# A change to a kernel

A Trainium2 kernel in raw Bass. Each change is traced through the code before it is run; then its result is given, and at the end why.

## The inputs

From the reference program:

~~~python
kernel_name = 'mk_seq_preln_d1_jaxref_r4_ec02d0'
~~~

The reference program's inputs, by name, type and shape:

~~~text
L0_attn_x: float32 [8, 1024, 256]
L0_attn_w_qkv: float32 [768, 256]
L0_attn_w_out: float32 [256, 256]
L0_attn_b_out: float32 [256]
L0_ffn_norm1_w: float32 [256]
L0_ffn_norm2_w: float32 [256]
L0_ffn_Wq: float32 [256, 256]
L0_ffn_Wdkv: float32 [128, 256]
L0_ffn_Wuk: float32 [256, 128]
L0_ffn_Wuv: float32 [256, 128]
L0_ffn_Wo: float32 [256, 256]
L0_ffn_ln_g: float32 [128]
L0_ffn_ln_b: float32 [128]
L0_ffn_gate_w: float32 [4, 256]
L0_ffn_gate_b: float32 [4]
L0_ffn_W1: float32 [4, 1024, 256]
L0_ffn_b1: float32 [4, 1024]
L0_ffn_W2: float32 [4, 256, 1024]
L0_ffn_b2: float32 [4, 256]
~~~

## The kernel

This version passes the check below. Parts that the changes do not touch are left out, as marked.

~~~python
from contextlib import ExitStack
import concourse.bass as bass
from concourse import mybir
P = 128
D = 256
HEADS, HD = 16, 16
LAT = 128
EXPERTS, HID = 4, 1024
B, T = 8, 1024
TT = T // P
DC = D // P
HC = HID // P
HALF = 512
GROUP = 4
GROUPS = HEADS // GROUP
VC = P // GROUP
PARTS = 3
TERMS = [(0, 0), (1, 0), (2, 0), (0, 1), (1, 1), (0, 2)]
STACK = len(TERMS) * HD
SCALE = 1.0 / 4.0
MASKED = -1e30
SLOTS = 3
UNROLL = 17
TILES = -(-(B * TT + EXPERTS - 1) // UNROLL) * UNROLL
GATHERED = 4
F32 = mybir.dt.float32
I32 = mybir.dt.int32
U32 = mybir.dt.uint32
BF16 = mybir.dt.bfloat16
ALU = mybir.AluOpType
ACT = mybir.ActivationFunctionType
AX_X = mybir.AxisListType.X
ROOT_GUESS = 0x5F3759DF
STEPS = []
for _h in range(2):
    for _kb in range(4 * _h + 4):
        _lo = max(_kb * P, _h * HALF)
        STEPS.append((_h, _kb, _lo, (_h + 1) * HALF - _lo))
NSTEP = len(STEPS)
NALL = GROUPS * NSTEP
UNITS = [("q", 0), ("k", 0), ("q", 1), ("k", 1)]
BEHIND = {0: [0, 1, 2, 3], 1: [0, 2, 1, 3]}
def closes(s):
    i = s % NSTEP
    return i == NSTEP - 1 or STEPS[i + 1][0] != STEPS[i][0]
def project_first(q):
    items = [(0, ("getx", q)), (0, ("table", 0, q)), (9, ("stat", 0, 0, q)), (10, ("stat", 0, 1, q)), (10, ("root", 0, q)),
             (11, ("norm", 0, 0, q)), (12, ("norm", 0, 1, q)), (13, ("turn", "xt0", 0, q)),
             (14, ("turn", "xt0", 1, q))]
    for n, u in enumerate(BEHIND[0]):
        at = (20, 24, 32, 36)[n]
        items += [(at, ("proj", 0, u, q)), (at + 1, ("split", 0, u, 0, 0, q)), (at + 1, ("swap", 0, u, q)),
                  (at + 1, ("sine", 0, u, q)), (at + 2, ("split", 0, u, 0, 1, q)), (at + 2, ("cosine", 0, u, q)),
                  (at + 2, ("split", 0, u, 1, 0, q)), (at + 3, ("parts", 0, u, 0, q)), (at + 3, ("split", 0, u, 1, 1, q)),
                  (at + 4, ("parts", 0, u, 1, q))]
    items += [(41, ("v", 0, 0, q)), (43, ("v", 0, 1, q))]
    return sorted(items, key=lambda x: x[0])
def project_second(q):
    items = [(0, ("turn", "yt0", 0, q)), (0, ("turn", "yt0", 1, q)), (1, ("table", 1, q)),
             (13, ("residual", q)), (15, ("op", 0, 0, q)), (15, ("op", 0, 1, q)),
             (16, ("stat", 1, 0, q)), (17, ("stat", 1, 1, q)), (18, ("root", 1, q)),
             (19, ("root", 4, q)), (20, ("norm", 1, 0, q)), (21, ("norm", 1, 1, q)),
             (22, ("turn", "xt1", 0, q)), (22, ("turn", "xt1", 1, q)), (23, ("lat", q)), (24, ("stat", 3, 0, q)),
             (24, ("stat", 3, 1, q)), (25, ("root", 3, q)), (26, ("norm", 3, 1, q)),
             (27, ("turn", "lt", 0, q)), (33, ("v", 1, 0, q)), (34, ("v", 1, 1, q))]
    for at, u in ((23, 0), (26, 2), (28, 1), (31, 3)):
        items += [(at, ("proj", 1, u, q)), (at + 1, ("swap", 1, u, q)), (at + 1, ("sine", 1, u, q)),
                  (at + 2, ("cosine", 1, u, q)), (at + 2, ("split", 1, u, 1, 0, q)), (at + 3, ("split", 1, u, 1, 1, q)),
                  (at + 4, ("parts", 1, u, 1, q))]
    return sorted(items, key=lambda x: x[0])
def finish(q):
    return [(1, ("turn", "yt1", 0, q)), (1, ("turn", "yt1", 1, q)), (2, ("op", 1, 0, q)), (2, ("op", 1, 1, q)),
            (3, ("stat", 2, 0, q)), (3, ("stat", 2, 1, q)), (4, ("root", 2, q)),
            (5, ("norm", 2, 0, q)), (6, ("norm", 2, 1, q)), (6, ("sum", q)), (7, ("turn", "xt2", 0, q)),
            (7, ("turn", "xt2", 1, q)), (8, ("gate", q)), (9, ("pick", q)), (10, ("oht", q)), (11, ("b2", 0, q)),
            (11, ("b2", 1, q)), (12, ("rows", q))]
LARGE = ()
def spread(own, others):
    items, done = [], 0
    for n, item in enumerate(own):
        upto = (n + 1) * len(others) // len(own)
        now = others[done:upto]
        if now and now[0][0] in LARGE:
            items.append(("begin", now[0]))
        items += [item] + now
        done = upto
    return items
def attention(a, q, beside):
    items = []
    beside = list(beside)
    for s in range(NALL):
        g, i = divmod(s, NSTEP)
        half = STEPS[i][0]
        own = [("num", a, s, pair, q) for pair in range(2)]
        if a == 0:
            per = 16 // (4 * half + 4)
            at = per * (i - 4 * half)
            own += [("den", a, g, n % GROUP, 4 * half + n // GROUP, q) for n in range(at, at + per)]
        if s >= 1:
            own.append(("pv", a, s - 1, q))
        if s >= 2 and closes(s - 2):
            own.append(("ot", a, (s - 2) // NSTEP, STEPS[(s - 2) % NSTEP][0], q))
        now = []
        while beside and beside[0][0] <= s:
            now.append(beside.pop(0)[1])
        items += spread(own, now)
    items += [("pv", a, NALL - 1, q), ("ot", a, GROUPS - 1, 1, q)]
    return items + [x for _, x in beside]
def maxima(g, q, at):
    return ([(at + n // 5, ("max", 1, g, n // TT, n % TT, q)) for n in range(GROUP * TT)]
            + [(at + 7, ("mx", 1, g, q)), (at + 7, ("maxrow", g, q))])
def merged(*lists):
    return sorted((x for items in lists for x in items), key=lambda x: x[0])
def second_attention(q, others):
    beside = [(0, ("group", 1, 1, q)), (NSTEP, ("group", 1, 2, q)), (2 * NSTEP, ("group", 1, 3, q))]
    for g in range(1, GROUPS):
        beside += maxima(g, q, NSTEP * (g - 1) + 2)
    return attention(1, q, merged(beside, others))
def items_of_start():
    alone = lambda part: [x for _, x in part]
    return (alone(project_first(0)) + [("group", 0, 0, 0)]
            + attention(0, 0, [(0, ("group", 0, 1, 0)), (NSTEP, ("group", 0, 2, 0)), (2 * NSTEP, ("group", 0, 3, 0))])
            + alone(project_first(1)) + [("group", 0, 0, 1)])
def items_of_loop():
    groups = [(0, ("group", 0, 1, 1)), (NSTEP, ("group", 0, 2, 1)), (2 * NSTEP, ("group", 0, 3, 1)),
              (3 * NSTEP, ("group", 1, 0, 0))]
    return (attention(0, 1, merged(finish(-1), project_second(0), groups, maxima(0, 0, 3 * NSTEP + 3)))
            + second_attention(0, merged(project_first(2), [(3 * NSTEP, ("group", 0, 0, 2))])))
def items_of_end():
    alone = lambda part: [x for _, x in part]
    return (alone(merged(finish(-1), project_second(0))) + [("group", 1, 0, 0)] + alone(maxima(0, 0, 0))
            + second_attention(0, []) + alone(finish(0)))
class Plan:
    USE_SLOT = ("turn", "proj", "swap", "v", "num", "den", "max", "op", "lat", "gate", "oht", "b2")
    def __init__(self, items):
        self.items = items
        self.first_of = {}
        def number(test):
            return {x: n for n, x in enumerate(x for x in items if test(x))}
        self.begun = {x[1] for x in items if x[0] == "begin"}
        uses = [x[1] if x[0] == "begin" else x for x in items if x not in self.begun]
        self.slot = {x: n for n, x in enumerate(x for x in uses if x[0] in self.USE_SLOT)}
        self.bank = number(lambda x: x[0] in ("ot", "mx"))
        self.pv = number(lambda x: x[0] == "pv")
        self.half = number(lambda x: x[0] == "pv" and closes(x[2]))
        self.unit = number(lambda x: x[0] == "proj")
        self.swap = number(lambda x: x[0] == "swap")
        self.cosine = number(lambda x: x[0] == "cosine")
        self.job = number(lambda x: x[0] == "split" and x[4] == 1)
        self.root = number(lambda x: x[0] == "root")
        self.normed = number(lambda x: x[0] == "norm" and x[2] == 1)
        self.pick = number(lambda x: x[0] == "pick")
        self.mx = number(lambda x: x[0] == "mx")
        self.getx = number(lambda x: x[0] == "getx")
        self.residual = number(lambda x: x[0] == "residual")
        self.table = number(lambda x: x[0] == "table")
        self.rows = number(lambda x: x[0] == "rows")
        self.at = {x: n for n, x in enumerate(items)}
        self.stacked, self.maxed, count, mcount = {}, {}, [0, 0], [0, 0]
        for x in items:
            if x[0] == "group":
                count[x[2] % 2] += 18 if x[1] == 0 else 9
                self.stacked[x[1:]] = count[x[2] % 2]
            if x[0] == "maxrow":
                mcount[x[1] % 2] += 1
                self.maxed[x[1:]] = mcount[x[1] % 2]
        self.stack_total, self.max_total = count, mcount
    def job_of(self, a, u, rotated, q):
        return self.job.get(("split", a, u, rotated, 1, q))
    def last_before(self, kind_test, item):
        n = self.at[item]
        found = [x for x in self.items[:n] if kind_test(x)]
        return found[-1] if found else None
def build(nc, x, wqkv, wout, bout, norms, wq, wdkv, wuk, wuv, wo, lnp, gate, gate_b, w1, b1, w2, b2,
          cos, sin, perm, ident_f, ident_b, mask_b, before, starts, tile_ids, token_ids, no_token, zero_row, zeros, out):
    rows = nc.dram_tensor("rows", ((B + 1) * T + 1, 2 * D), F32, kind="Internal").ap()
    chosen = nc.dram_tensor("chosen", (B + 1, P, TT, EXPERTS), F32, kind="Internal").ap()
    build_sequences(nc, x, wqkv, wout, bout, norms, wq, wdkv, wuk, wuv, wo, lnp, gate, gate_b, b2,
                    cos, sin, perm, ident_f, ident_b, mask_b, zeros, rows, chosen)
    build_experts(nc, rows, chosen, norms, w1, b1, w2, ident_f, before, starts, tile_ids, token_ids, no_token,
                  zero_row, out)
def build_sequences(nc, x, wqkv, wout, bout, norms, wq, wdkv, wuk, wuv, wo, lnp, gate, gate_b, b2,
                    cos, sin, perm, ident_f, ident_b, mask_b, zeros, rows, chosen):
    scratch = nc.dram_tensor("head_parts", (6, HEADS, PARTS, HD, T), BF16, kind="Internal").ap()
    max_scratch = nc.dram_tensor("max_parts", (2, PARTS, GROUP, T), BF16, kind="Internal").ap()
    with ExitStack() as ctx:
        def sb(name, shape, dt=F32):
            return ctx.enter_context(nc.sbuf_tensor(name, shape, dt))
        def sem(name):
            return ctx.enter_context(nc.semaphore(name))
        slots = [ctx.enter_context(nc.psum_tensor(f"slot{i}", [P, 2 * HALF], F32)) for i in range(SLOTS)]
        o_bank = ctx.enter_context(nc.psum_tensor("o_bank", [P, HALF], F32))
        t_bank = ctx.enter_context(nc.psum_tensor("t_bank", [P, HALF], F32))
        wqkv_sb = sb("wqkv_sb", [P, DC, 3 * D])
        wout_sb = sb("wout_sb", [P, DC, D])
        wq_sb = sb("wq_sb", [P, DC, D])
        wdkv_sb = sb("wdkv_sb", [P, DC, LAT])
        wuk_sb = sb("wuk_sb", [P, D])
        wuv_sb = sb("wuv_sb", [P, D])
        wo_sb = sb("wo_sb", [P, DC, D])
        gate_sb = sb("gate_sb", [P, DC, EXPERTS])
        bout_sb = sb("bout_sb", [P, D])
        gate_b_sb = sb("gate_b_sb", [P, EXPERTS])
        norms_sb = sb("norms_sb", [P, 2, DC])
        ln_sb = sb("ln_sb", [P, 2])
        b2_sb = sb("b2_sb", [EXPERTS, D])
        perm_sb = sb("perm_sb", [P, 2, P])
        idf = sb("idf", [P, P])
        idb = sb("idb", [P, P], BF16)
        mask_sb = sb("mask_sb", [P, 2, P], BF16)
        table_sb = sb("table_sb", [P, 2, T])
        xs = sb("xs", [P, TT, D])
        y0 = sb("y0", [P, TT, D])
        xn = sb("xn", [P, TT, D])
        zs = sb("zs", [P, TT, D])
        xt = sb("xt", [P, DC, T])
        tmp = sb("tmp", [P, 4 * T])
        qs = [tmp[:, 0:T], tmp[:, T:2 * T]]
        y0t = tmp[:, 0:DC * T].rearrange("p (c n) -> p c n", c=DC)
        cosq = tmp[:, 2 * T:3 * T]
        rot = tmp[:, 3 * T:4 * T]
        rest = sb("rest", [P, T])
        parts = sb("parts", [P, 2, PARTS, T], BF16)
        vs = [sb(f"vs{a}", [P, TT, HEADS, HD + 1]) for a in range(2)]
        plain = sb("plain", [P, 2, 2, GROUP * T], BF16)
        turned = sb("turned", [P, 2, 2, GROUP * T], BF16)
        xin = plain[:, 0, 0, :].bitcast(F32).rearrange("p (t d) -> p t d", t=TT)
        prob = sb("prob", [P, 2, GROUP * HALF])
        o_sb = sb("o_sb", [P, 2, HALF])
        sums = sb("sums", [P, TT, HEADS])
        recip = sb("recip", [P, 16])
        stats = sb("stats", [P, TT, 6])
        mv = sb("mv", [P, TT, 2])
        t8 = sb("t8", [P, 6, TT])
        xn_flat = xn[:].rearrange("p t d -> p (t d)")
        latn, latt = xn_flat[:, 0:T], xn_flat[:, T:2 * T]
        maxes = sb("maxes", [P, GROUP * TT])
        mrow = sb("mrow", [GROUP * TT, 2, P])
        mpart = sb("mpart", [GROUP * TT, PARTS, P], BF16)
        logits = sb("logits", [P, TT, EXPERTS])
        top = sb("top", [P, TT])
        onehot = sb("onehot", [P, TT, EXPERTS])
        oht = rest[0:EXPERTS, :]
        s_const = sem("s_const")
        values_padded = sem("values_padded")
        ones_written = sem("ones_written")
        slot_filled = [sem(f"slot_filled{i}") for i in range(SLOTS)]
        slot_drained = [sem(f"slot_drained{i}") for i in range(SLOTS)]
        v_step = sem("v_step")
        x_landed = sem("x_landed")
        residual_landed = sem("residual_landed")
        table_landed = sem("table_landed")
        normed = sem("normed")
        bias_added = sem("bias_added")
        cos_done = sem("cos_done")
        rot_done = sem("rot_done")
        split_done = sem("split_done")
        onehot_ready = sem("onehot_ready")
        parts_out = [sem(f"parts_out{i}") for i in range(2)]
        stack_in = [sem(f"stack_in{i}") for i in range(2)]
        pv_done = sem("pv_done")
        o_drained = sem("o_drained")
        t_filled = sem("t_filled")
        t_drained = sem("t_drained")
        max_split = sem("max_split")
        max_out = sem("max_out")
        max_in = [sem(f"max_in{i}") for i in range(2)]
        rows_out = sem("rows_out")
        in_loop = ([v_step, x_landed, residual_landed, table_landed, normed, bias_added,
                    cos_done, rot_done, split_done, onehot_ready, pv_done, o_drained, t_filled, t_drained,
                    max_split, max_out, rows_out] + slot_filled + slot_drained + parts_out + stack_in + max_in)
        consts = [(wqkv_sb, wqkv), (wout_sb, wout), (wq_sb, wq), (wdkv_sb, wdkv), (wuk_sb, wuk), (wuv_sb, wuv),
                  (wo_sb, wo), (gate_sb, gate), (bout_sb, bout), (gate_b_sb, gate_b), (norms_sb, norms),
                  (ln_sb, lnp), (b2_sb, b2), (perm_sb, perm), (idf, ident_f), (idb, ident_b), (mask_sb, mask_b),
                  (xs, zeros), (xn, zeros), (zs, zeros)]
        with nc.Block(no_gpsimd_drain=True) as block:
            @block.sync
            def _(sp):
                for dst, src in consts:
                    sp.dma_start(dst[:], src).then_inc(s_const, 16)
                sp.wait_ge(s_const, 16 * len(consts))
            @block.vector
            def _(dve):
                for a in range(2):
                    nc.vector.memset(vs[a][:, :, :, HD:HD + 1], 1.0).then_inc(values_padded, 1)
                nc.vector.memset(o_bank[:], 0.0).then_inc(values_padded, 1)
                dve.wait_ge(values_padded, 3)
            @block.gpsimd
            def _(pool):
                for par in range(2):
                    nc.gpsimd.memset(turned[STACK:STACK + PARTS, par, 1, :], 1.0).then_inc(ones_written, 1)
                pool.wait_ge(ones_written, 2)
        def run(items, b):
            plan = Plan(items)
            def filled(eng, key):
                n = plan.slot[key]
                eng.wait_ge(slot_filled[n % SLOTS], n // SLOTS + 1)
                return slots[n % SLOTS]
            def wait_drained(eng, key):
                n = plan.slot[key]
                eng.wait_ge(slot_drained[n % SLOTS], n // SLOTS + 1)
            def drained(key):
                return slot_drained[plan.slot[key] % SLOTS]
            def wait_normed(eng, which, q):
                eng.wait_ge(normed, plan.normed[("norm", which, 1, q)] + 1)
            def x_of(q):
                return x[bass.ds(b + q, 1)].rearrange("b (t p) d -> p (b t) d", p=P)
            def unit_before(n):
                return next(k for k, m in plan.unit.items() if m == n - 2)
            with nc.Block(no_gpsimd_drain=True) as block:
                @block.sync
                def _(sp):
                    def load_stack(dst, row, g, side, par):
                        h0 = GROUP * g
                        at = 0
                        for term in ([[0, 1, 2], [0, 1], [0]] if side == 0 else [[0], [0], [0], [1], [1], [2]]):
                            n = len(term) * HD
                            src = scratch[row, h0:h0 + GROUP, term[0]:term[-1] + 1].rearrange("h t d n -> (t d) h n")
                            sp.dma_start(dst[at:at + n, :].rearrange("p (h n) -> p h n", h=GROUP),
                                         src).then_inc(stack_in[par], 16)
                            at += n
                    out_count = [0, 0]
                    for item in items:
# ... lines 324 to 349 left out
                        elif kind == "group":
                            a, g = item[1:3]
                            par = g % 2
                            prior = plan.last_before(lambda k: k[0] == "pv" and k[2] // NSTEP % 2 == par
                                                     and k[2] % NSTEP == NSTEP - 2, item)
                            if prior:
                                sp.wait_ge(pv_done, plan.pv[prior] + 1)
# ... lines 357 to 367 left out
                        elif kind == "maxrow":
# ... lines 369 to 375 left out
                            sp.wait_ge(max_out, 16 * PARTS * (n + 1))
                            sp.dma_start(turned[STACK:STACK + PARTS, par, 0, :].rearrange("p (h n) -> p h n", h=GROUP),
                                         max_scratch[par]).then_inc(max_in[par], 16)
                        elif kind == "rows":
# ... lines 380 to 405 left out
                def _(pe):
                    def take(key):
                        n = plan.slot[key]
                        if n >= SLOTS:
                            pe.wait_ge(slot_drained[n % SLOTS], n // SLOTS)
                        return slots[n % SLOTS]
                    def give(key, ins):
                        ins.then_inc(slot_filled[plan.slot[key] % SLOTS], 1)
                    def part_of(key, part, n):
                        if key not in plan.begun:
                            return range(n)
                        return range(n // 2) if part == 0 else range(n // 2, n)
                    def turn(key, part):
                        what, c, q = key[1:]
# ... lines 420 to 424 left out
                        elif what == "lt":
                            wait_normed(pe, 3, q)
                            src = lambda t: latn[:, t * P:(t + 1) * P]
                        else:
                            if what == "xt1":
                                wait_normed(pe, 1, q)
                            elif what == "xt2":
                                wait_normed(pe, 2, q)
                            else:
                                last_ot = plan.last_before(lambda k: k[0] == "ot" and k[1] == 1, key)
                                if last_ot:
# ... lines 436 to 442 left out
                    def project(key, part):
                        a, u, q = key[1:]
                        tensor, blk = UNITS[u]
                        if a == 1 and tensor == "k":
                            wait_drained(pe, ("turn", "lt", 0, q))
                        else:
                            for c in range(DC):
                                wait_drained(pe, ("turn", f"xt{a}", c, q))
                        slot = take(key)
                        for half in part_of(key, part, 2):
# ... lines 453 to 455 left out
                            elif a == 1:
                                pairs = [(wq_sb[:, c, blk * P:(blk + 1) * P], xt[:, c, cols]) for c in range(DC)]
                            else:
                                at = (tensor == "k") * D + blk * P
                                pairs = [(wqkv_sb[:, c, at:at + P], xt[:, c, cols]) for c in range(DC)]
                            for c, (w, r) in enumerate(pairs):
                                last = nc.tensor.matmul(slot[:, cols], w, r, start=c == 0, stop=c == len(pairs) - 1)
                        if part:
                            give(key, last)
                    def swap(key):
                        a, u, q = key[1:]
                        wait_drained(pe, ("proj", a, u, q))
                        slot = take(key)
                        for half in range(2):
                            cols = slice(half * HALF, (half + 1) * HALF)
                            last = nc.tensor.matmul(slot[:, cols], perm_sb[:, a, :], qs[plan.swap[key] % 2][:, cols],
                                                    start=True, stop=True)
                        give(key, last)
                    def token_rows(key, part, l, w, width):
                        slot = take(key)
                        per = 2 * HALF // width
                        first = per * key[-2] if isinstance(key[-2], int) else 0
                        for i in part_of(key, part, per):
                            n = len(w)
                            for c in range(n):
                                last = nc.tensor.matmul(slot[:, i * width:(i + 1) * width], l(c, first + i), w[c],
                                                        start=c == 0, stop=c == n - 1)
                        if part:
                            give(key, last)
                    def channels(c, t):
                        return xt[:, c, t * P:(t + 1) * P]
                    def head(buf, par, side, j, rows_):
                        return buf[0:rows_, par, side, j * T:(j + 1) * T]
                    for item in items:
# ... lines 490 to 499 left out
                        elif kind == "v":
                            if item[1] == 0:
                                token_rows(item, part, channels, [wqkv_sb[:, c, 2 * D:3 * D] for c in range(DC)], D)
                            else:
                                wait_drained(pe, ("turn", "lt", 0, q))
                                token_rows(item, part, lambda c, t: latt[:, t * P:(t + 1) * P], [wuv_sb[:]], D)
                        elif kind == "op":
# ... lines 507 to 509 left out
                            if a == 0:
                                token_rows(item, part, lambda c, t: y0t[:, c, t * P:(t + 1) * P],
                                           [wout_sb[:, c, :] for c in range(DC)], D)
                            else:
                                token_rows(item, part, channels, [wo_sb[:, c, :] for c in range(DC)], D)
                        elif kind == "lat":
# ... lines 516 to 533 left out
                        elif kind == "b2":
                            wait_drained(pe, ("oht", q))
                            token_rows(item, part, lambda c, t: oht[:, t * P:(t + 1) * P], [b2_sb[:]], D)
                        elif kind == "num":
                            a, s, pair = item[1:4]
                            g, i = divmod(s, NSTEP)
                            half, kb, lo, w = STEPS[i]
                            diagonal = lo == kb * P
                            rows_ = STACK + PARTS * a
                            if i == 0 and pair == 0:
                                if a == 0 and (a, g, q) in plan.stacked:
                                    pe.wait_ge(stack_in[g % 2], 16 * plan.stacked[(a, g, q)])
# ... lines 546 to 552 left out
                            for k in range(2):
                                j = 2 * pair + k
                                dst = slot[:, k * HALF:k * HALF + w]
                                last = nc.tensor.matmul(
# ... lines 557 to 561 left out
                            give(item, last)
                        elif kind == "den":
                            g, j, qb = item[2:5]
                            slot = take(item)
# ... lines 566 to 570 left out
                        elif kind == "max":
# ... lines 572 to 576 left out
                            lhs = head(turned, g % 2, 0, j, STACK)[:, qb * P:(qb + 1) * P]
                            for at in range(0, w, HALF):
                                end = min(at + HALF, w)
                                nc.tensor.matmul(slot[:, at:end], lhs, head(turned, g % 2, 1, j, STACK)[:, at:end],
                                                 start=True, stop=end < w)
                            last = nc.tensor.matmul(slot[:, w - P:w], idb[:], mask_sb[:, 1, :], start=False, stop=True)
                            give(item, last)
                        elif kind == "pv":
                            a, s = item[1:3]
                            g, i = divmod(s, NSTEP)
                            half, kb, lo, w = STEPS[i]
                            for pair in range(2):
                                wait_drained(pe, ("num", a, s, pair, q))
                            n = sum(m < plan.pv[item] for m in (plan.pv[k] for k in plan.half))
                            if kb == 0 and n >= 1:
                                pe.wait_ge(o_drained, n)
                            for j in range(GROUP):
                                last = nc.tensor.matmul(
                                    o_bank[32 * j:32 * j + HD + 1, lo - half * HALF:HALF],
                                    vs[a][:, kb, GROUP * g + j, :],
                                    prob[:, plan.pv[item] % 2, j * HALF:j * HALF + w],
                                    start=kb == 0, stop=closes(s), tile_position=(0, 32 * j))
                            last.then_inc(pv_done, 1)
                        elif kind == "ot":
                            a, g, half = item[1:4]
                            n = plan.half[("pv", a, NSTEP * g + (3 if half == 0 else NSTEP - 1), q)]
                            pe.wait_ge(o_drained, n + 1)
                            if plan.bank[item] >= 1:
# ... lines 605 to 609 left out
                        elif kind == "mx":
                            wait_drained(pe, ("max", 1, item[2], GROUP - 1, TT - 1, q))
                            if plan.bank[item] >= 1:
                                pe.wait_ge(t_drained, plan.bank[item])
                            nc.tensor.transpose(t_bank[0:GROUP * TT, 0:P], maxes[:, :], idf[:]).then_inc(t_filled, 1)
                @block.scalar
                def _(act):
                    for item in items:
# ... lines 618 to 631 left out
                        elif kind == "v" and item[1] == 0:
                            h = item[2]
                            slot = filled(act, item)
                            nc.scalar.activation(vs[0][:, 4 * h:4 * h + 4, :, 0:HD],
                                                 slot[:].rearrange("p (t h d) -> p t h d", t=4, h=HEADS),
                                                 ACT.Copy).then_inc(drained(item), 1)
                        elif kind == "num":
                            s, pair = item[2:4]
                            w = STEPS[s % NSTEP][3]
                            n = plan.pv[("pv", item[1], s, q)]
                            if pair == 0 and n >= 2:
                                act.wait_ge(pv_done, n - 1)
                            slot = filled(act, item)
                            dst = prob[:, n % 2, 2 * pair * HALF:(2 * pair + 2) * HALF]
                            nc.scalar.activation(dst.rearrange("p (h n) -> p h n", h=2)[:, :, 0:w],
                                                 slot[:].rearrange("p (h n) -> p h n", h=2)[:, :, 0:w],
                                                 ACT.Exp, scale=SCALE).then_inc(drained(item), 1)
                        elif kind == "den":
                            g, j, qb = item[2:5]
                            slot = filled(act, item)
                            h = GROUP * g + j
                            nc.scalar.activation(slot[:], slot[:], ACT.Exp, scale=SCALE,
                                                 accum_out=sums[:, qb, h:h + 1]).then_inc(drained(item), 1)
# ... lines 655 to 671 left out
                def _(dve):
                    steps = [0]
                    def link(ins):
                        steps[0] += 1
                        ins.then_inc(v_step, 1)
                        dve.wait_ge(v_step, steps[0])
                    def token_stats(which, part, q):
                        if which == 0 and part == 0:
                            dve.wait_ge(x_landed, 16 * (plan.getx[("getx", q)] + 1))
                        src = {0: lambda t: xin[:, t, :], 1: lambda t: xs[:, t, :], 2: lambda t: zs[:, t, :],
                               3: lambda t: latn[:, t * P:(t + 1) * P]}[which]
                        for t in range(4 * part, 4 * part + 4):
                            ins = nc.vector.bn_stats(stats[:, t, :], src(t))
                        link(ins)
                        for t in range(4 * part, 4 * part + 4):
                            ins = nc.vector.bn_aggr(mv[:, t, :], stats[:, t, :])
                        link(ins)
                    def root(item):
                        which = item[1]
                        eps = 1e-6 if which in (2, 4) else 1e-5
                        if which == 4:
                            link(nc.vector.tensor_tensor(t8[:, 3, :], mv[:, :, 1], t8[:, 2, :], ALU.mult))
                            link(nc.vector.tensor_tensor(t8[:, 3, :], t8[:, 3, :], t8[:, 2, :], ALU.mult))
                            src = t8[:, 3, :]
                        elif which == 2:
                            link(nc.vector.tensor_tensor(t8[:, 3, :], mv[:, :, 0], mv[:, :, 0], ALU.mult))
                            link(nc.vector.tensor_tensor(t8[:, 3, :], t8[:, 3, :], mv[:, :, 1], ALU.add))
                            src = t8[:, 3, :]
                        else:
                            src = mv[:, :, 1]
                        dst = t8[:, 4 if which in (2, 4) else 2, :]
                        a, h = t8[:, 0, :], t8[:, 5, :]
                        link(nc.vector.tensor_scalar(a, src, eps, None, ALU.add))
# ... lines 705 to 714 left out
                    def norm(item):
# ... lines 716 to 730 left out
                        elif which == 2:
                            for t in tiles:
                                ins = nc.vector.tensor_scalar(xn[:, t, :], zs[:, t, :], t8[:, 4, t:t + 1], None, ALU.mult)
                        else:
                            for t in range(TT):
                                ins = nc.vector.tensor_scalar(latn[:, t * P:(t + 1) * P], latn[:, t * P:(t + 1) * P],
                                                              mv[:, t, 0:1], t8[:, 2, t:t + 1], ALU.subtract, ALU.mult)
                        if part == 1:
                            ins.then_inc(normed, 1)
                            wait_normed(dve, which, q)
                        else:
                            link(ins)
                    def split(item):
# ... lines 744 to 746 left out
                        par = job % 2
                        src = rot if rotated else qs[n % 2]
                        if not second:
                            if not rotated:
# ... lines 751 to 754 left out
                            link(nc.vector.tensor_tensor(rest[:], src, parts[:, par, 0, :], ALU.subtract))
                        else:
                            link(nc.vector.tensor_copy(parts[:, par, 1, :], rest[:]))
                            nc.vector.tensor_tensor(parts[:, par, 2, :], rest[:], parts[:, par, 1, :],
                                                    ALU.subtract).then_inc(split_done, 1)
                            dve.wait_ge(split_done, job + 1)
                    for item in items:
# ... lines 762 to 768 left out
                        elif kind == "turn" and item[1] != "xt0":
# ... lines 770 to 773 left out
                            elif what in ("xt1", "xt2"):
                                ins = nc.vector.tensor_scalar(xt[:, c, :], slot[:], norms_sb[:, int(what[2]) - 1, c:c + 1],
                                                              None, ALU.mult)
                            else:
                                dst = y0t if what == "yt0" else xt
                                ins = nc.vector.tensor_copy(dst[:, c, :], slot[:])
                            ins.then_inc(drained(item), 1)
# ... lines 781 to 811 left out
                        elif kind in ("op", "b2"):
                            h = item[-2]
                            if kind == "op" and item[1] == 0 and h == 0:
                                dve.wait_ge(bias_added, plan.residual[("residual", q)] + 1)
                            dst = zs if kind == "op" and item[1] == 1 else xs
                            slot = filled(dve, item)
                            part = dst[:, 4 * h:4 * h + 4, :].rearrange("p t d -> p (t d)")
# ... lines 819 to 843 left out
                        elif kind == "max":
# ... lines 845 to 847 left out
                            if prior and j == 0 and qb == 0:
                                dve.wait_ge(t_filled, plan.bank[prior] + 1)
                            at = j * TT + qb
                            nc.vector.reduce_max(maxes[:, at:at + 1], slot[:, 0:(qb + 1) * P],
                                                 AX_X).then_inc(drained(item), 1)
                        elif kind == "mx":
                            n = plan.mx[item]
                            dve.wait_ge(t_filled, plan.bank[item] + 1)
                            if n >= 1:
                                dve.wait_ge(max_out, 16 * PARTS * n)
                            nc.vector.tensor_scalar(mrow[:, 0, :], t_bank[0:GROUP * TT, 0:P], -1.0, None,
                                                    ALU.mult).then_inc(t_drained, 1)
                            dve.wait_ge(t_drained, plan.bank[item] + 1)
# ... lines 861 to 870 left out
                        elif kind == "ot":
                            a, g, half = item[1:4]
                            rc = recip[:].rearrange("p (t h) -> p t h", t=4)
                            turned_o = t_bank[:].rearrange("p (t h c) -> p t h c", t=4, h=GROUP)
                            dve.wait_ge(t_filled, plan.bank[item] + 1)
                            if a == 0:
                                wait_drained(dve, ("den", 0, g, GROUP - 1, 4 * half + 3, q))
                                link(nc.vector.reciprocal(rc, sums[:, 4 * half:4 * half + 4, GROUP * g:GROUP * (g + 1)]))
                            else:
                                link(nc.vector.reciprocal(rc.unsqueeze(3), turned_o[:, :, :, HD:HD + 1]))
                            dst = (xn if a else y0)[:, 4 * half:4 * half + 4, :].rearrange("p t (h d) -> p t h d", h=HEADS)
                            nc.vector.tensor_tensor(dst[:, :, GROUP * g:GROUP * (g + 1), :], turned_o[:, :, :, 0:HD],
                                                    rc.unsqueeze(3).to_broadcast([P, 4, GROUP, HD]),
                                                    ALU.mult).then_inc(t_drained, 1)
            for s in in_loop:
# ... lines 886 to 891 left out
def build_experts(nc, rows, chosen, norms, w1, b1, w2, ident_f, before, starts, tile_ids, token_ids, no_token,
                  zero_row, out):
    table = nc.dram_tensor("token_of_slot", (P * TILES, 1), U32, kind="Internal").ap()
    out_rows = out.rearrange("b t d -> (b t) d")
    NT = B * TT
    with ExitStack() as ctx:
        def sb(name, shape, dt=F32):
            return ctx.enter_context(nc.sbuf_tensor(name, shape, dt))
        def sem(name):
            return ctx.enter_context(nc.semaphore(name))
        def pb(name, shape):
            return ctx.enter_context(nc.psum_tensor(name, shape, F32))
# ... lines 904 to 978 left out
            def _(pe):
                pe.wait_ge(s_const, 16 * (len(consts) + 1))
                oh_flat = oh[:].rearrange("p t e -> p (t e)")
                nc.tensor.matmul(h_ps[:, 0:NT * EXPERTS], before_sb[:, 0, :], oh_flat, start=True, stop=True)
                nc.tensor.matmul(h_ps[:, HALF:HALF + NT * EXPERTS], before_sb[:, 1, :], oh_flat,
                                 start=True, stop=True).then_inc(ranked, 1)
# ... lines 985 to 987 left out
                def link(ins):
                    steps[0] += 1
                    ins.then_inc(d_step, 1)
                    dve.wait_ge(d_step, steps[0])
# ... lines 992 to 1030 left out
            def _(pool):
                pool.wait_ge(placed, 1)
                pool.wait_ge(table_cleared, 32)
                for t in range(NT):
                    pool.indirect_dma_start(table, bass.IndirectOffsetOnAxis(ap=place[:, t:t + 1], axis=0),
                                            token_ids_sb[:, t:t + 1], None).then_inc(scattered, 16)
        in_loop = ([now_ready, x_turned, x_drained, h_made, h_drained, h_turned, ht_drained, y_made, y_added])
        def over_rounds(r, i, n):
            return r * (16 * len(range(i, UNROLL, GATHERED))) + 16 * n
# ... lines 1040 to 1043 left out
                    def gather(k):
                        if k >= GATHERED:
                            pool.wait_ge(y_added, k - GATHERED + 1)
                        pool.indirect_dma_start(
                            xg[:, k % GATHERED, :], None, rows,
                            bass.IndirectOffsetOnAxis(ap=now[:, k:k + 1], axis=0)).then_inc(gathered[k % GATHERED], 16)
                    def store(k):
                        pool.wait_ge(y_added, k + 1)
                        pool.indirect_dma_start(
                            out_rows, bass.IndirectOffsetOnAxis(ap=now_out[:, k:k + 1], axis=0),
                            yo[:, k % GATHERED, :], None, bounds_check=B * T - 1,
                            oob_is_err=False).then_inc(stored[k % GATHERED], 16)
# ... lines 1056 to 1068 left out
                    def turn_x(k):
                        pe.wait_ge(gathered[k % GATHERED], over_rounds(r, k % GATHERED, k // GATHERED + 1))
                        if k >= 2:
                            pe.wait_ge(x_drained, k - 1)
                        for c in range(DC):
                            last = nc.tensor.transpose(x_ps[k % 2][:, c * P:(c + 1) * P],
                                                       xg[:, k % GATHERED, c * P:(c + 1) * P], idf[:])
                        last.then_inc(x_turned, 1)
                    def hidden(k, e):
                        pe.wait_ge(x_drained, k + 1)
                        if k >= 1:
                            pe.wait_ge(h_drained, k)
                        for half in range(2):
                            for c in range(DC):
                                w = w1_sb[:, bass.ds(e, 1), c * HID + half * HALF:c * HID + (half + 1) * HALF]
                                last = nc.tensor.matmul(h_ps[:, half * HALF:(half + 1) * HALF],
                                                        xgt[:, k % 2, c * P:(c + 1) * P],
                                                        w.rearrange("p e n -> p (e n)"), start=c == 0, stop=c == DC - 1)
                        last.then_inc(h_made, 1)
                    def turn_h(k):
                        pe.wait_ge(h_drained, k + 1)
                        if k >= 1:
                            pe.wait_ge(ht_drained, k)
                        for c in range(HC):
                            last = nc.tensor.transpose(ht_ps[:, c, :], hs[:, k % 2, c * P:(c + 1) * P], idf[:])
                        last.then_inc(h_turned, 1)
                    def outputs(k, e):
                        pe.wait_ge(ht_drained, k + 1)
                        if k >= 2:
                            pe.wait_ge(y_added, k - 1)
                        for c in range(HC):
                            w = w2_sb[:, bass.ds(e, 1), c * D:(c + 1) * D]
                            last = nc.tensor.matmul(y_ps[k % 2][:, 0:D], hst[:, k % 2, c, :],
                                                    w.rearrange("p e n -> p (e n)"), start=c == 0, stop=c == HC - 1)
                        last.then_inc(y_made, 1)
# ... lines 1104 to 1119 left out
                    def move_x(k):
                        act.wait_ge(x_turned, k + 1)
                        if k >= 2:
                            act.wait_ge(h_made, k - 1)
                        for c in range(DC):
                            ins = nc.scalar.activation(xgt[:, k % 2, c * P:(c + 1) * P], x_ps[k % 2][:, c * P:(c + 1) * P],
                                                       ACT.Copy, scale=norms_sb[:, 1, c:c + 1])
                        ins.then_inc(x_drained, 1)
# ... lines 1128 to 1158 left out
def kernel(L0_attn_x, L0_attn_w_qkv, L0_attn_w_out, L0_attn_b_out, L0_ffn_norm1_w, L0_ffn_norm2_w, L0_ffn_Wq,
# ... lines 1160 to 1165 left out
    def chunked(w):
        w = np.asarray(w)
        return np.ascontiguousarray(w.T.reshape(-1, P, w.shape[0]).transpose(1, 0, 2))
    def columns(v):
        v = np.asarray(v)
        v = v.reshape(*v.shape[:-1], -1, P)
        return np.ascontiguousarray(np.moveaxis(v, -1, 0))
    def every_partition(v):
        return np.ascontiguousarray(np.broadcast_to(np.asarray(v), (P, np.asarray(v).shape[-1])))
    f32 = np.float32
    half = HD // 2
# ... lines 1177 to 1191 left out
    ident = np.eye(P, dtype=f32)
    at = np.arange(P)
    keys_first = np.where(at[:, None] > at[None, :], MASKED, 0.0)
    mask = np.stack([keys_first, keys_first.T], 1)
    before = np.stack([at[:, None] < at[None, :], np.ones((P, P), bool)], 1).astype(f32)
    NT = B * TT
    token_ids = (T + at[:, None] + P * np.arange(NT)[None, :]).astype(np.uint32)
    W1, W2 = np.asarray(L0_ffn_W1), np.asarray(L0_ffn_W2)
    arrays = {
# ... lines 1201 to 1219 left out
    for name, a in arrays.items():
        arrays[name] = a = np.ascontiguousarray(a)
        args[name] = nc.dram_tensor("in_" + name, a.shape, mybir.dt.from_np(a.dtype), kind="ExternalInput").ap()
    out = nc.dram_tensor("out_x", (B, T, D), F32, kind="ExternalOutput").ap()
# ... lines 1224 to 1227 left out
~~~

## The check

Each version is built for the chip and then run in the instruction-level simulator with its race detector on. The run must end, and the outputs must be finite and agree with the reference within bounds. A version can fail by a data race, a semaphore race, a deadlock, NaN or inf, wrong values, a read of memory that it has not written, or a refusal by the build. The simulator fills memory that was never written with NaN and refuses most reads of bytes that still belong to an earlier tile. The race detector takes semaphore waits and drains, with what follows from them, as order. Queue order serves between TensorE's matmuls and transposes, except in the row-tile case below; on another engine it does not order a compute instruction's write after an earlier compute instruction's read, whatever the distance. It also counts as data races, when nothing orders them, two engines on one PSUM bank and 32-partition quadrant, reads included; two matmuls from different row tiles of one tiling mode into one bank and quadrant; and two Pool instructions in which different Q7 cores both read or both write the same 16 partitions, the cores being counted from each operand's start partition. A wait on an engine's compute instruction covers its earlier compute instructions. Most reads of SBUF or PSUM bytes last written under another tensor's name are refused, padding included.

## Change 1, to the kernel above

~~~diff
--- before.py
+++ after.py
@@ -91,15 +91,19 @@
     for s in range(NALL):
         g, i = divmod(s, NSTEP)
         half = STEPS[i][0]
-        own = [("num", a, s, pair, q) for pair in range(2)]
+        own = [("num", a, s, 0, q)]
         if a == 0:
             per = 16 // (4 * half + 4)
             at = per * (i - 4 * half)
-            own += [("den", a, g, n % GROUP, 4 * half + n // GROUP, q) for n in range(at, at + per)]
+            dens = [("den", a, g, n % GROUP, 4 * half + n // GROUP, q) for n in range(at, at + per)]
+            own += dens[:per // 2]
         if s >= 1:
             own.append(("pv", a, s - 1, q))
         if s >= 2 and closes(s - 2):
             own.append(("ot", a, (s - 2) // NSTEP, STEPS[(s - 2) % NSTEP][0], q))
+        own.append(("num", a, s, 1, q))
+        if a == 0:
+            own += dens[per // 2:]
         now = []
         while beside and beside[0][0] <= s:
             now.append(beside.pop(0)[1])
~~~

### Trace

1. The single hunk is in `attention`.
 - `own` now begins with only `("num", a, s, 0, q)`. `("num", a, s, 1, q)` is appended after `pv` of `s - 1` and `ot` of `s - 2`.
 - For `a == 0`, the first `per // 2` `den` items stay in front of `pv`, and the rest go behind the second `num`.
 - Touched through order: the PSUM slot rotation, `prob`, `pv_done`, `slot_filled`, `slot_drained`, the two parities of `plain` and `turned`, and the neighbours that `spread` interleaves. Shapes and counts stay.

2. Are all items still issued? STEPS has i = 0..3 for half 0 and i = 4..11 for half 1, so NSTEP = 12. Half 0 has `per` = 4, split 2 and 2; half 1 has `per` = 2, split 1 and 1. Each half still yields 16 `den` items. The length of `own` is unchanged, so `spread` still emits every neighbour.

3. Does `prob` stay safe? ACT waits only for `pair == 0 and n >= 2`, with `act.wait_ge(pv_done, n - 1)`.
 - For n = 2 it waits for 1, so `pv` 0 is done; pair 1 comes later on the same ACT stream and inherits that wait.
 - On PE, `pv` waits for both `num` pairs through `wait_drained(pe, ("num", a, s, pair, q))`. For `pv` of s = 0, issued in step 1, `num(0,1)` was issued in step 0.
 - The order is closed by those waits.

4. Can the new order deadlock?
 - In step s, PE issues `num(s,0)`, then `pv(s-1)`, then `num(s,1)`. ACT drains `num(s,0)` once `pv(s-2)` is done, and that was issued in step s-1, before `num(s-1,1)`. `pv(s-1)` needs `num(s-1,1)` drained, which stands earlier on both streams.
 - Slot numbers come from the same item list, and `take` waits for `n // SLOTS` drains of that slot. No cycle appears.

5. Does `ot` still see its sums? DVE waits on `("den", 0, g, GROUP - 1, 4 * half + 3, q)`. That is n = 15, issued at i = 3 or i = 11. The `ot` comes two steps later, so this `den` precedes it on PE and ACT.

6. Which waits rely on where `pv` stands? The SP `group` branch frees a buffer parity this way: `prior` is the last `pv` with `k[2] // NSTEP % 2 == par` and `k[2] % NSTEP == NSTEP - 2`, then `sp.wait_ge(pv_done, plan.pv[prior] + 1)`.
 - It names step 10 of a group, not step 11. Before the change, step 11 issued `num(11,0)`, `num(11,1)`, its two `den` items and then `pv(10)`. Completion of `pv(10)` therefore covered every read of that group's stacks by `num` and `den`.
 - Now step 11 issues `num(11,0)`, one `den`, `pv(10)`, then `num(11,1)` and the second `den`. `closes(9)` is false, so no `ot` stands between.

7. Follow the first case, in `items_of_start`, with a = 0, q = 0.
 - `("group", 0, 2, 0)` sits beside step 12, and par = 0. The last matching `pv` is s = 10, `plan.pv` = 10, so SP waits for `pv_done >= 11` and then loads the parity-0 stacks through `load_stack`.
 - When `pv_done` reaches 11, `num(11,1)` has not necessarily started. It belongs to group 0, also parity 0, and reads heads j = 2 and 3.
 - `load_stack` writes `dst[at:at + n, :]` for all four heads, so it covers those bytes.

8. Could something else order the DMA behind `num(11,1)`?
 - `stack_in` orders later `num` reads behind the loads, not loads behind older reads.
 - At this point SP's neighbouring items are only `group` items, and the head parts of q = 0 were produced in `project_first(0)`.
 - Lines 357 to 367 and the exact `num` operands are left out. The 18 loads counted for a = 0 fill both stack buffers, so either choice of operand is overwritten.
 - The Trainium skill's architecture page says the engines run in parallel and synchronize only through semaphores. PE program order after `pv(10)` therefore gives SP nothing. The write races the read.

9. The fault recurs. Group 3 of a = 0 waits on `pv` s = 22 while `num(23,1)` still reads parity 1, and its second `den` reads too. With a = 1, `("group", 1, 2, q)` and `("group", 1, 3, q)` have the same gap. The values may survive because a DMA takes about 2 µs, but the ordering is missing on every schedule.

10. Weighing: slots, `prob` and `ot` hold. The stack reload depended on `pv(NSTEP - 2)` following all `num` and `den` items of the last step, and the move breaks that. The first failure expected is the detector reporting the group-2 load into parity 0 against the matmul of `num(11,1)`. An unseen wait in lines 357 to 367 is the remaining doubt.

Verdict before the run: it fails with a data race (chance of passing: 5 in 100).

### Result

The version failed with a data race.

~~~text
RaceCondition: Single-core race (core 0)
READ(plain) without proper synchronization with prior op WRITE(plain) that updates stack_in0 to 304, but this READ only waited on stack_in0 >= 288. The prior op is SDMA packets on HWDGE queue of SP (qSPDynamicHW) engines 0,1,2,3,4,5,6,7,8,9,10,11,12,13,14,15 (#83 on engine 0).
Prior Instruction I-184 :  SP DMACopy wait:S[slot_filled1]>=1 out=[dt.bfloat16@plain_set:[[16384, 48], [1024, 4], [1, 1024]]] in=[dt.bfloat16@head_parts_set+393216:[[1024, 48], [49152, 4], [1, 1024]]] queue=qSPDynamicHW mode=Copy oob_is_err=True cce_op=AluOpType.bypass single_packet=False ant_dge_precooked=True  update:S[stack_in0]+=16
Current Instruction I-642 :  PE Matmult wait:S[slot_drained1]>=22 out=[dt.float32@slot1_set:[[1024, 128], [1, 512]]] in=[dt.bfloat16@plain_set+7168:[[16384, 96], [1, 512]], dt.bfloat16@plain_set+3968:[[16384, 96], [1, 128]]] start_tensor_calc=True stop_tensor_calc=True tile_size=(128, 128) tile_position=(0, 0) 
~~~

## Trying a fix

Steps 6 to 8 found it. The PE read I-642, offsets 3968 and 7168, is head 3, block 7: the second `den` of step 11, not `num(11,1)`. Write I-184 lifts `stack_in0` from 288 (16 × 18) to 304. SP must wait for that parity's last reader.

~~~diff
--- before.py
+++ after.py
@@ -359,4 +359,7 @@
                             if prior:
                                 sp.wait_ge(pv_done, plan.pv[prior] + 1)
+                                wait_drained(sp, plan.last_before(
+                                    lambda k: (k[0] == "num" and k[2] // NSTEP % 2 == par)
+                                    or (k[0] == "den" and k[2] % 2 == par), item))
                             for i in range(2):
                                 if out_count[i]:
~~~

ACT drains the last reader only after its final matmul, so the added wait covers all earlier PE reads of that parity, for both values of `a`. Every reader of the retiring group stands before the `group` item, so no cycle arises. Later increments of that slot semaphore follow the counted drain through `take`. The remaining risk is another load in left-out lines, such as `getx` into `xin`, that relied on the old place of `pv`; it seems small. Chance of passing: 88 in 100.

The patched version passed the check.

The run confirms that making SP wait for the parity's last `num` or `den` clears the reported race; the patched version was not run on a chip. It cures the fault and keeps the reordering. The wait is for the ACT drain, slightly more than the PE read needs. The older `pv_done` wait now adds no order. The `getx` remark guessed at left-out lines.

## Why change 1 failed

The deciding rule, from the code and the Trainium skill's architecture page, is that engines synchronize only through semaphores: a `pv_done` wait covers the PE work issued up to that `pv` and nothing behind it. In the passing kernel both `num` and both `den` items of step 11 preceded `pv(10)` on PE, which made the SP wait sufficient. A chip could also read overwritten stacks; corruption there was not run.

The trace in hindsight. The forecast of the failure was right, and step 6 decided it.

Step 5 is false in "The `ot` comes two steps later" for group 3, half 1: that `ot` stands in the tail, directly after `pv` of `NALL - 1`. The `den` still precedes it.

Step 10 is false in "against the matmul of `num(11,1)`": the reported read is the second `den`, which step 6 had listed.

Step 8 left lines 357 to 367 and the `num` operands open. The report shows that no unseen wait saved the case; the operands remain unprinted. The further gaps of step 9 were not run separately. The patched version's wait is in the shared `group` branch, so it applies to both parities and both values of `a`.

To carry over. When an engine's work is reordered around an instruction whose semaphore lets a DMA refill a buffer that the work reads, check that the waits before the DMA still cover every read of the old contents.
